# Ordering of the transposed-adjacency buffer reuse in the diffuse and message phases of a three-phase graph kernel

A Trainium2 kernel in raw Bass, reviewed for correctness before it was run.

## The reference

~~~python
import numpy as np
import jax
import jax.numpy as jnp
def _softmax(x, axis=-1):
    return jax.nn.softmax(x, axis=axis)
def _gelu(x):
    return jax.nn.gelu(x, approximate=True)
def _silu(x):
    return jax.nn.silu(x)
def _sigmoid(x):
    return jax.nn.sigmoid(x)
def _layernorm(x, axis=-1, eps=1e-05):
    m = jnp.mean(x, axis=axis, keepdims=True)
    v = jnp.var(x, axis=axis, keepdims=True)
    return (x - m) / jnp.sqrt(v + eps)
def _scatter_add(tgt, idx, src, axis=0):
    return tgt.at[idx].add(src)
def _segment_sum(src, seg, n):
    return jax.ops.segment_sum(src, seg, n)
kernel_name = 'mk_adj_preln_d2_adj_r2_2fbaab'
def setup_inputs(seed: int=0):
    np.random.seed(seed)
    _w = jnp.asarray
    def _rec_inputs():
        import jax
        import jax.numpy as jnp
        _gk = jax.random.key(seed)
        x = -0.0005207 + 1.001 * jax.random.normal(jax.random.fold_in(_gk, 1), (4096, 128), jnp.float32)
        _a = jax.random.bernoulli(jax.random.fold_in(_gk, 2), 0.00390625, (4096, 4096))
        _a = jnp.logical_or(_a, jnp.swapaxes(_a, -1, -2))
        _a = jnp.logical_or(_a, jnp.eye(4096, dtype=bool))
        _af = _a.astype(jnp.float32)
        _af = _af * jax.random.uniform(jax.random.fold_in(_gk, 3), (4096, 4096), jnp.float32, 0.05, 5.41998)
        adj = _af
        return (x, adj)
    x, adj = _rec_inputs()
    def _L0_gnn_setup():
        import jax, jax.numpy as jnp
        import numpy as np
        N = 4096
        C = 128
        key = jax.random.key(seed)
        k1, k2, k3 = jax.random.split(key, 3)
        x = jax.random.normal(k1, (N, C), dtype=jnp.float32)
        evals = jax.random.uniform(k2, (N,), dtype=jnp.float32)
        evecs = jax.random.normal(k3, (N, N), dtype=jnp.float32)
        t = jnp.ones((1,), dtype=jnp.float32)
        return {'x': x, 'evals': evals, 'evecs': evecs, 't': t}
    _L0_gnn_all = _L0_gnn_setup()
    _L0_gnn_in = {k: v for k, v in _L0_gnn_all.items() if k in ('evals', 't')}
    del _L0_gnn_all
    def _L1_gnn_setup():
        import jax, jax.numpy as jnp
        import numpy as np
        N = 4096
        D = 128
        CUTOFF = 1.0
        MU = 1.0
        SIGMA = 0.5
        def sensitivity(r, mu, sigma):
            return jnp.exp(-(1.0 / r - 1.0 / mu) ** 2 / (2.0 * sigma * sigma))
        key = jax.random.key(seed)
        k_z, k_d, k_w = jax.random.split(key, 3)
        z = jax.random.normal(k_z, (N, D), dtype=jnp.float32)
        dist_matrix = jax.random.uniform(k_d, (N, N), dtype=jnp.float32) * 2.0 + 0.05
        W = jax.random.normal(k_w, (D, D), dtype=jnp.float32)
        B = jnp.zeros((D,), dtype=jnp.float32)
        return {'z': z, 'dist_matrix': dist_matrix, 'W': W, 'B': B}
    _L1_gnn_all = _L1_gnn_setup()
    _L1_gnn_in = {k: v for k, v in _L1_gnn_all.items() if k in ('W', 'B')}
    del _L1_gnn_all
    return {'x': x, 'adj': adj, 'L0_gnn_evals': _L0_gnn_in['evals'], 'L0_gnn_t': _L0_gnn_in['t'], 'L1_gnn_W': _L1_gnn_in['W'], 'L1_gnn_B': _L1_gnn_in['B']}
def reference(x, adj, L0_gnn_evals, L0_gnn_t, L1_gnn_W, L1_gnn_B):
    import jax
    import jax.numpy as jnp
    def _L0_gnn_ref(x, evals, evecs, t):
        import jax, jax.numpy as jnp
        import numpy as np
        N = 4096
        C = 128
        t_eff = jnp.clip(t[0], 1e-08, None)
        x_spec = jnp.einsum('nk,nc->kc', evecs, x)
        coefs = jnp.exp(-evals * t_eff)[:, None]
        out = jnp.einsum('nk,kc->nc', evecs, coefs * x_spec)
        return out
    def _L1_gnn_ref(z, dist_matrix, W, B):
        import jax, jax.numpy as jnp
        import numpy as np
        N = 4096
        D = 128
        CUTOFF = 1.0
        MU = 1.0
        SIGMA = 0.5
        def sensitivity(r, mu, sigma):
            return jnp.exp(-(1.0 / r - 1.0 / mu) ** 2 / (2.0 * sigma * sigma))
        msg = z @ W + B
        sens = sensitivity(dist_matrix, MU, SIGMA)
        weights = jnp.where(dist_matrix < CUTOFF, sens, 0.0)
        return weights @ msg
    h = jnp.maximum(_layernorm(x, axis=-1), 0.0)
    x = x + _L0_gnn_ref(h, L0_gnn_evals, adj, L0_gnn_t)
    h = jnp.maximum(_layernorm(x, axis=-1), 0.0)
    x = x + _L1_gnn_ref(h, adj, L1_gnn_W, L1_gnn_B)
    return x
_drawn_inputs = setup_inputs
def setup_inputs(seed=0):
    import zlib
    import numpy as np
    out = dict(_drawn_inputs(seed))
    spreads = {'L1_gnn_B': (0.0, 0.8)}
    factors = {'L1_gnn_W': 8.0}
    for name, (base, spread) in spreads.items():
        noise = np.random.default_rng([zlib.crc32(name.encode()), seed]).standard_normal(out[name].shape)
        drawn = base * np.exp(spread * noise) if base else spread * noise
        out[name] = jnp.asarray(drawn.astype(out[name].dtype))
    for name, factor in factors.items():
        out[name] = (out[name] * factor).astype(out[name].dtype)
    return out
~~~

## The kernel before

This version failed with a data race:

~~~text
RaceCondition: Single-core race (core 0)
WRITE(adj_t) without proper synchronization with prior op READ(adj_t) which is DVE instruction #289, but this WRITE is only synchronized with DVE instructions through #288.
Prior Instruction I-2263 : DVE TensorScalarPtr wait:S[inv_done]>=33 out=[dt.float32@work_set+4096:[[16384, 128], [1, 1024]]] in=[dt.float32@adj_t_set+1024:[[8192, 128], [1, 1024]], 1, dt.float32@work_set+12288:[[16384, 128], [1, 1024]]] op0=AluOpType.subtract reverse0=False op1=AluOpType.mult reverse1=False apply_transpose=False is_tensor_scalar_addr=False is_scalar_tensor_tensor=True is_tensor_tensor_scan=False negate_second_output=False  update:S[z_done]++1
Current Instruction I-2276 : DVE StreamTranspose wait:S[mag_done]>=33 out=[dt.float32@adj_t_set+1024:[[8192, 128], [1, 1024]]] in=[dt.float32@unit_set+8256:[[16384, 128], [32, 2], [256, 16], [1, 32]]]  update:S[diffuse_turned]++1
~~~

~~~python
import concourse.bass as bass
from concourse import mybir
from contextlib import ExitStack
def adjacency_diffusion_message_kernel(nc: bass.Bass, x_in: bass.AP, adj: bass.AP, evals: bass.AP, t_in: bass.AP,
                                       w_in: bass.AP, b_in: bass.AP, out: bass.AP):
    fp32 = mybir.dt.float32
    ALU = mybir.AluOpType
    ACT = mybir.ActivationFunctionType
    P = 128
    N, C = x_in.shape
    BLOCKS = 4
    ROWS = BLOCKS * P
    TILES = 8
    COLS = TILES * P
    CHUNKS = N // ROWS
    STRIPS = N // COLS
    UNITS = CHUNKS * STRIPS
    BODY = 8
    BODIES = UNITS // BODY
    SPECTRUM, DIFFUSE, MESSAGE, DRAIN = range(4)
    N_W = {SPECTRUM: 2, DIFFUSE: 2, MESSAGE: 4}
    FIRST_W = {SPECTRUM: 0, DIFFUSE: 2, MESSAGE: 4}
    STORED = FIRST_W[MESSAGE]
    GROUPS = TILES // 2
    QUADS = 4
    B32 = 32
    R_BLOCKS = ROWS // B32
    RING = 4
    LOADS = UNITS // RING
    MSG_LAG = 4
    EPS = 1e-5
    T_MIN = 1e-8
    R_TINY = float(2.0 ** -30)
    SIGN_OFF = 0x7FFFFFFF
    assert N_W[SPECTRUM] == N_W[DIFFUSE] == FIRST_W[DIFFUSE] == 2 and TILES * B32 * QUADS == COLS
    assert STORED == N_W[SPECTRUM] + N_W[DIFFUSE] and STORED + N_W[MESSAGE] == TILES
    adj_full = adj.rearrange("(n b p) (k c) -> n k p b c", b=BLOCKS, p=P, c=COLS)
    adj_quads = adj.rearrange("(n r i) (k q c) -> n k q i r c", r=R_BLOCKS, i=B32, q=QUADS, c=COLS // QUADS)
    ev_quads = evals.rearrange("(k q t j) -> k t q j", q=QUADS, t=TILES, j=B32)
    x_chunks = x_in.rearrange("(n b p) c -> n p b c", b=BLOCKS, p=P)
    out_chunks = out.rearrange("(n b p) c -> n p b c", b=BLOCKS, p=P)
    w_dram = nc.dram_tensor("weights_t", [CHUNKS, STRIPS, P, STORED, ROWS], fp32).ap()
    ctx = ExitStack()
    with ctx:
        def sb(name, shape):
            return ctx.enter_context(nc.sbuf_tensor(name, shape, fp32))
        def sem(name):
            return ctx.enter_context(nc.semaphore(name))
        unit = sb("unit", [P, RING, BLOCKS * COLS])
        unit_full = unit[:, :, :].rearrange("p r (b c) -> p r b c", b=BLOCKS)
        unit_quads = unit[:, :, :].rearrange("p r (b c) -> p r b c", b=R_BLOCKS)
        MSG_COLS = N_W[MESSAGE] * B32
        E_PART = R_BLOCKS * MSG_COLS
        unit_msg = unit[:, :, 0:E_PART].rearrange("p r (b c) -> p r b c", b=R_BLOCKS)
        w_back = unit[:, :, E_PART:E_PART + STORED * ROWS].rearrange("p r (t n) -> p r t n", t=STORED)
        x = sb("x", [P, CHUNKS, BLOCKS, C])
        h = sb("h", [P, CHUNKS, BLOCKS, C])
        msg = h[:, :, :, :].rearrange("p n b c -> p (n b) c")
        adj_t = sb("adj_t", [P, 2, TILES, ROWS])
        work = sb("work", [P, 4, RING * 2 * ROWS])
        s = work[:, 0, :].rearrange("p (t c) -> p t c", c=C)
        def ring(first, n_quarters):
            return work[:, first:first + n_quarters, :].rearrange("p a (r n) -> p (a r) n", n=ROWS * N_W[MESSAGE]
                                                                  if n_quarters == 2 else 2 * ROWS)
        stage = work[:, 2, 0:2 * 2 * ROWS].rearrange("p (r n) -> p r n", r=2)
        mag = {SPECTRUM: ring(1, 1), DIFFUSE: ring(1, 1), MESSAGE: ring(0, 2)}
        weight = {SPECTRUM: ring(3, 1), DIFFUSE: ring(3, 1), MESSAGE: ring(2, 2)}
        spec_t = sb("spec_t", [P, TILES, P])
        acc_t = sb("acc_t", [P, ROWS])
        h2 = sb("h2", [P, BLOCKS, C])
        h2_t = sb("h2_t", [P, TILES, P])
        ident = sb("ident", [P, P])
        w_sb = sb("w_sb", [C, C])
        b_sb = sb("b_sb", [P, C])
        ev_rows = sb("ev_rows", [N // P, P])
        t_sb = sb("t_sb", [P, 1])
        t_neg = sb("t_neg", [P, 1])
        coef = sb("coef", [P, N // P])
        bn = sb("bn", [P, 2, BLOCKS, 6])
        mv = sb("mv", [P, 2, BLOCKS, 2])
        ln_var = sb("ln_var", [P, 2, BLOCKS])
        rstd0 = sb("rstd0", [P, 2, BLOCKS])
        newton = sb("newton", [P, 2, BLOCKS])
        rstd = sb("rstd", [P, 2, BLOCKS])
        eps_sb = sb("eps_sb", [P, 1])
        tiny_sb = sb("tiny_sb", [P, 1])
        ps = ctx.enter_context(nc.psum_tensor("ps", [P, 8, 512], fp32))
        x_here = [sem(f"x_here{c}") for c in range(CHUNKS)]
        small_here = sem("small_here")
        ident_ready = sem("ident_ready")
        eps_ready = sem("eps_ready")
        t_ready = sem("t_ready")
        ev_transposed = sem("ev_transposed")
        coef_ready = sem("coef_ready")
        unit_here = [sem(f"unit_here{i}") for i in range(RING)]
        spectrum_used = sem("spectrum_used")
        turned = sem("turned")
        copied = sem("copied")
        diffuse_turned = sem("diffuse_turned")
        message_turned = sem("message_turned")
        mag_done = sem("mag_done")
        ln_done = sem("ln_done")
        inv_done = sem("inv_done")
        z_done = sem("z_done")
        sq_done = sem("sq_done")
        exp_done = sem("exp_done")
        weight_done = sem("weight_done")
        w_stored = [sem(f"w_stored{i}") for i in range(RING)]
        w_here = [sem(f"w_here{i}") for i in range(RING)]
        spec_copied = sem("spec_copied")
        spec_turned = sem("spec_turned")
        s_ready = sem("s_ready")
        diffuse_done = sem("diffuse_done")
        message_done = sem("message_done")
        acc_copied = sem("acc_copied")
        acc_turned = sem("acc_turned")
        x1_ready = sem("x1_ready")
        bn_done = sem("bn_done")
        mv_done = sem("mv_done")
        lnvar_done = sem("lnvar_done")
        rstd0_done = sem("rstd0_done")
        nr1_done = sem("nr1_done")
        nr2_done = sem("nr2_done")
        nr3_done = sem("nr3_done")
        rstd_done = sem("rstd_done")
        centred_done = sem("centred_done")
        h_ready = sem("h_ready")
        h2_turned = sem("h2_turned")
        h2t_ready = sem("h2t_ready")
        msg_summed = sem("msg_summed")
        msg_ready = sem("msg_ready")
        out_ready = sem("out_ready")
        out_stored = sem("out_stored")
        def bodies(eng, phase, period, periods=BODY):
            for j in range(periods):
                period(phase, 0, True, j)
            if phase != DRAIN:
                with eng.Fori(1, BODIES) as b:
                    for j in range(BODY):
                        period(phase, b, False, j)
        def count(phase, b, j):
            return phase * UNITS + BODY * b + j
        def late(phase, first, j, lag):
            return phase - 1 if first and j < lag else phase
        def tails(phase, b, first, j):
            found = [(phase, 2 * b, j - 4)] if phase != DRAIN else []
            if not first:
                found += [(phase, 2 * (b - 1), j + 4), (phase, 2 * (b - 1) + 1, j)]
            elif phase > 0:
                found += [(phase - 1, CHUNKS - 2, j + 4), (phase - 1, CHUNKS - 1, j)]
            return [f for f in found if f[0] in (DIFFUSE, MESSAGE) and f[2] >= 1]
        def ended_strip(phase, b, first):
            if phase == SPECTRUM and not first:
                return b - 1
            if phase == DIFFUSE and first:
                return STRIPS - 1
            return None
        def w_tiles(phase):
            first_tile = FIRST_W[DIFFUSE] if phase == DIFFUSE else 0
            return slice(first_tile, first_tile + N_W[phase])
        def from_adj(ph):
            return adj_t[:, :, w_tiles(ph), :].rearrange("p s t n -> p s (t n)")
        unit_tiles = unit[:, :, :].rearrange("p r (bq t j) -> p r t bq j", t=TILES, j=B32)
        def strip_of(phase, b, first, j, step):
            return b - 1 if not first else BODIES - 1
        def parity(j, step):
            return 1 if step == j else 0
        def tail_bank(phase, chunk_parity):
            return chunk_parity + (2 if phase == DIFFUSE else 0)
        block = ctx.enter_context(nc.Block())
        @block.sync
        def _(sp):
            def period(phase, b, first, j):
                g = count(phase, b, j)
                u = BODY * b + j
                slot = j % RING
                if phase != DRAIN:
                    old = late(phase, first, j, RING)
                    if old == SPECTRUM:
                        sp.wait_ge(spectrum_used, g - RING + 1)
                        sp.wait_ge(z_done, g - RING + 1)
                    elif old == DIFFUSE:
                        sp.wait_ge(diffuse_turned, GROUPS * (g - RING - UNITS) + GROUPS)
                    elif old == MESSAGE:
                        sp.wait_ge(message_turned, u - RING + 1)
                    if phase == SPECTRUM:
                        sp.dma_start(unit_full[:, slot], adj_full[j, b]).then_inc(unit_here[slot], 16)
                    else:
                        for q in range(QUADS):
                            src = adj_quads[2 * b + j // STRIPS, j % STRIPS, q]
                            dst = unit_quads if phase == DIFFUSE else unit_msg
                            if phase == MESSAGE:
                                src = src[:, :, STORED * B32:TILES * B32]
                            sp.dma_start(dst[q * B32:(q + 1) * B32, slot], src).then_inc(unit_here[slot], 16)
                if late(phase, first, j, BODY) == SPECTRUM:
                    bb = BODIES - 1 if first else b - 1
                    sp.wait_ge(copied, BODY * bb + j + 1)
                    sp.dma_start(w_dram[j, bb][:, 0:N_W[SPECTRUM], :],
                                 stage[:, j % 2].rearrange("p (t n) -> p t n", n=ROWS)).then_inc(w_stored[j % RING], 16)
                if late(phase, first, j, 7) == DIFFUSE:
                    jj = (j - 7) % BODY
                    bb = b if j >= 7 else (BODIES - 1 if first else b - 1)
                    f = FIRST_W[DIFFUSE]
                    sp.wait_ge(weight_done, count(DIFFUSE, bb, jj) + 1)
                    sp.dma_start(w_dram[2 * bb + jj // STRIPS, jj % STRIPS][:, f:f + N_W[DIFFUSE], :],
                                 weight[DIFFUSE][:, jj % RING].rearrange("p (t n) -> p t n", n=ROWS))\
                        .then_inc(w_stored[jj % RING], 16)
                if late(phase, first, j, 4) == MESSAGE:
                    jj = (j - 4) % BODY
                    bb = b if j >= 4 else (BODIES - 1 if first else b - 1)
                    v = BODY * bb + jj
                    sp.wait_ge(x_here[0], 16)
                    sp.wait_ge(w_stored[jj % RING], 16 * (LOADS + BODY // RING * bb + jj // RING + 1))
                    if phase == MESSAGE and first and j == 4:
                        for i in range(RING):
                            sp.wait_ge(w_stored[i], 16 * LOADS)
                    if late(phase, first, j, 4 + RING) == MESSAGE:
                        sp.wait_ge(message_done, v - RING + 1)
                    sp.dma_start(w_back[:, jj % RING],
                                 w_dram[2 * bb + jj // STRIPS, jj % STRIPS]).then_inc(w_here[jj % RING], 16)
            sp.dma_start(x[:, 0], x_chunks[0]).then_inc(x_here[0], 16)
            sp.dma_start(unit_full[:, 0], adj_full[0, 0]).then_inc(unit_here[0], 16)
            sp.dma_start(x[:, 1], x_chunks[1]).then_inc(x_here[1], 16)
            for j in range(1, BODY):
                period(SPECTRUM, 0, True, j)
                if j + 1 < CHUNKS:
                    sp.dma_start(x[:, j + 1], x_chunks[j + 1]).then_inc(x_here[j + 1], 16)
            with sp.Fori(1, BODIES) as b:
                for j in range(BODY):
                    period(SPECTRUM, b, False, j)
            bodies(sp, DIFFUSE, period)
            bodies(sp, MESSAGE, period)
            bodies(sp, DRAIN, period, 4)
        @block.gpsimd
        def _(pool):
            nc.gpsimd.memset(tiny_sb[:, :], R_TINY).then_inc(eps_ready, 1)
            nc.gpsimd.memset(eps_sb[:, :], EPS).then_inc(eps_ready, 1)
            nc.gpsimd.memset(ident[:, :], 0.0).then_inc(ident_ready, 1)
            pool.wait_ge(ident_ready, 1)
            nc.gpsimd.affine_select(out=ident[:, :], in_=ident[:, :], compare_op=ALU.not_equal, fill=1.0, base=0,
                                    pattern=[[-1, P]], channel_multiplier=1).then_inc(ident_ready, 1)
        @block.scalar
        def _(act):
            def copy_unit(phase, b, first, j):
                if late(phase, first, j, 4) != SPECTRUM:
                    return
                jj = (j - 4) % BODY
                bb = b if j >= 4 else (BODIES - 1 if first else b - 1)
                if not (phase == SPECTRUM and first and j < 6):
                    old = (j - 6) % BODY
                    ob = b if j >= 6 else (BODIES - 1 if first else b - 1)
                    act.wait_ge(w_stored[old % RING], 16 * (BODY // RING * ob + old // RING + 1))
                act.wait_ge(turned, BODY * bb + jj + 1)
                bank, n = 4 + 2 * (jj % 2), N_W[SPECTRUM]
                nc.scalar.activation(stage[:, jj % 2], ps[:, bank:bank + n, :].rearrange("p t n -> p (t n)"),
                                     ACT.Copy).then_inc(copied, 1)
            def mag_unit(phase, b, first, j):
                u = BODY * b + j
                act.wait_ge(diffuse_turned, GROUPS * u + FIRST_W[DIFFUSE] // 2 + 1)
                act.wait_ge(weight_done, UNITS + u - RING + 1)
                nc.scalar.activation(mag[DIFFUSE][:, j % RING], from_adj(DIFFUSE)[:, j % 2],
                                     ACT.Abs).then_inc(mag_done, 1)
            def ln_unit(phase, b, first, j):
                ph = late(phase, first, j, 1)
                if ph not in (SPECTRUM, DIFFUSE, MESSAGE):
                    return
                g = count(phase, b, j) - 1
                slot = (j - 1) % RING
                act.wait_ge(mag_done, g + 1)
                old = late(phase, first, j, 1 + RING)
                bb = b if j >= 1 + RING else (b - 1 if not first else BODIES - 1)
                loads = BODY // RING * bb + ((j - 1 - RING) % BODY) // RING + 1
                if old == SPECTRUM:
                    act.wait_ge(turned, g - RING + 1)
                elif old == DIFFUSE and ph == DIFFUSE:
                    act.wait_ge(w_stored[slot], 16 * (LOADS + loads))
                elif old == DIFFUSE and j == 1:
                    for i in (2, 3):
                        act.wait_ge(w_stored[i], 16 * LOADS)
                elif old == DIFFUSE and j in (3, 4):
                    for i in (2 * (j - 3), 2 * (j - 3) + 1):
                        act.wait_ge(w_stored[i], 16 * 2 * LOADS)
                elif old == MESSAGE:
                    act.wait_ge(message_done, g - RING - MESSAGE * UNITS + 1)
                nc.scalar.activation(weight[ph][:, slot], mag[ph][:, slot], ACT.Ln,
                                     bias=tiny_sb[:, :]).then_inc(ln_done, 1)
            def square_unit(phase, b, first, j):
                ph = late(phase, first, j, 2)
                if ph not in (SPECTRUM, DIFFUSE, MESSAGE):
                    return
                g = count(phase, b, j) - 2
                slot = (j - 2) % RING
                act.wait_ge(z_done, g + 1)
                nc.scalar.activation(weight[ph][:, slot], mag[ph][:, slot], ACT.Square).then_inc(sq_done, 1)
            def inv_unit(phase, b, first, j):
                ph = late(phase, first, j, 1)
                if ph not in (SPECTRUM, DIFFUSE, MESSAGE):
                    return
                g = count(phase, b, j) - 1
                slot = (j - 1) % RING
                act.wait_ge(ln_done, g + 1)
                nc.scalar.activation(weight[ph][:, slot], weight[ph][:, slot], ACT.Exp,
                                     scale=-1.0).then_inc(inv_done, 1)
            def exp_unit(phase, b, first, j):
                ph = late(phase, first, j, 2)
                if ph not in (SPECTRUM, DIFFUSE, MESSAGE):
                    return
                g = count(phase, b, j) - 2
                slot = (j - 2) % RING
                act.wait_ge(sq_done, g + 1)
                nc.scalar.activation(weight[ph][:, slot], weight[ph][:, slot], ACT.Exp,
                                     scale=-2.0).then_inc(exp_done, 1)
            def rstd_start(n, par):
                act.wait_ge(mv_done, n + 1)
                if not isinstance(n, int) or n >= 2:
                    act.wait_ge(rstd_done, n - 1)
                nc.scalar.activation(ln_var[:, par], mv[:, par, :, 1], ACT.Ln,
                                     bias=eps_sb[:, :]).then_inc(lnvar_done, 1)
                act.wait_ge(lnvar_done, n + 1)
                nc.scalar.activation(rstd0[:, par], ln_var[:, par], ACT.Exp, scale=-0.5).then_inc(rstd0_done, 1)
            def period(phase, b, first, j):
                strip = ended_strip(phase, b, first)
                if strip is not None and j == 0:
                    act.wait_ge(spectrum_used, BODY * (strip + 1))
                    nc.scalar.activation(spec_t[:, :, :].rearrange("p t (q j) -> p q t j", q=QUADS),
                                         ps[:, 0:2, :].rearrange("p a (q t j) -> p (a q) t j", q=2, t=TILES),
                                         ACT.Copy).then_inc(spec_copied, 1)
                for ph, chunk, step in tails(phase, b, first, j):
                    n = chunk + (CHUNKS if ph == MESSAGE else 0)
                    if (ph, step) in ((DIFFUSE, 1), (MESSAGE, 4)):
                        par = parity(j, step)
                        if ph == DIFFUSE:
                            act.wait_ge(diffuse_done, GROUPS * STRIPS * (chunk + 1))
                        else:
                            act.wait_ge(message_done, STRIPS * (chunk + 1))
                        act.wait_ge(acc_turned, n)
                        nc.scalar.activation(acc_t[:, :], ps[:, par, :], ACT.Copy).then_inc(acc_copied, 1)
                    if (ph, step) == (DIFFUSE, 4):
                        par = parity(j, step)
                        act.wait_ge(h2_turned, chunk + 1)
                        nc.scalar.activation(
                            h2_t[:, :, :].rearrange("p t (a q j) -> p a q t j", a=2, q=2)[:, par],
                            ps[:, tail_bank(ph, par), :].rearrange("p (q t j) -> p q t j", q=2, t=TILES), ACT.Relu).then_inc(h2t_ready, 1)
                    if (ph, step) == (MESSAGE, 6):
                        act.wait_ge(out_ready, chunk + 1)
                        act.dma_start(out_chunks[chunk], x[:, chunk]).then_inc(out_stored, 16)
                copy_unit(phase, b, first, j)
                ln_unit(phase, b, first, j)
                square_unit(phase, b, first, j)
                inv_unit(phase, b, first, j)
                exp_unit(phase, b, first, j)
                if phase == DIFFUSE:
                    mag_unit(phase, b, first, j)
                for ph, chunk, step in tails(phase, b, first, j):
                    if (ph, step) == (DIFFUSE, 2):
                        rstd_start(CHUNKS + chunk, parity(j, step))
                if phase == SPECTRUM and first and j + 2 < CHUNKS:
                    rstd_start(j + 2, j % 2)
            for k in range(STRIPS):
                act.dma_start(ev_rows[k * TILES:(k + 1) * TILES, :].rearrange("t (q j) -> t q j", q=QUADS),
                              ev_quads[k]).then_inc(small_here, 16)
            act.dma_start(t_sb[:, :], t_in.partition_broadcast(P)).then_inc(small_here, 16)
            act.dma_start(w_sb[:, :], w_in).then_inc(small_here, 16)
            act.dma_start(b_sb[:, :], b_in.partition_broadcast(P)).then_inc(small_here, 16)
            nc.scalar.preload_act_table_set("natural_log_exp_and_others")
            act.wait_ge(eps_ready, 2)
            rstd_start(0, 0)
            act.wait_ge(ev_transposed, 1)
            act.wait_ge(t_ready, 1)
            nc.scalar.activation(coef[:, :], ps[:, 2, 0:N // P], ACT.Exp, scale=t_neg[:, :]).then_inc(coef_ready, 1)
            rstd_start(1, 1)
            bodies(act, SPECTRUM, period)
            bodies(act, DIFFUSE, period)
            bodies(act, MESSAGE, period)
            bodies(act, DRAIN, period, 7)
            act.wait_ge(out_stored, 16 * CHUNKS)
        @block.vector
        def _(dve):
            def diffuse_turn(b, first, j, q):
                u = BODY * b + j
                if q == 0:
                    dve.wait_ge(unit_here[j % RING],
                                16 * (LOADS + QUADS * (BODY // RING * b + j // RING + 1)))
                if not (first and j < 2):
                    dve.wait_ge(diffuse_done, GROUPS * (u - 2) + q + 1)
                if q * 2 == FIRST_W[DIFFUSE] and not (first and j < 2):
                    dve.wait_ge(mag_done, UNITS + u - 1)
                src = unit_quads[:, j % RING, :, 2 * q * B32:(2 * q + 2) * B32].rearrange("p r (t i) -> p t r i", t=2)
                dst = adj_t[:, j % 2, 2 * q:2 * q + 2, :].rearrange("p t (r i) -> p t r i", i=B32)
                nc.vector.transpose(dst, src).then_inc(diffuse_turned, 1)
            def message_turn(b, first, j):
                dve.wait_ge(unit_here[j % RING],
                            16 * (LOADS + QUADS * (LOADS + BODY // RING * b + j // RING + 1)))
                if first and j < 2:
                    dve.wait_ge(diffuse_done, GROUPS * (UNITS - 1 + j))
                for q in range(N_W[MESSAGE] // 2):
                    src = unit_msg[:, j % RING, :, 2 * q * B32:(2 * q + 2) * B32]\
                        .rearrange("p r (t i) -> p t r i", t=2)
                    dst = adj_t[:, j % 2, 2 * q:2 * q + 2, :].rearrange("p t (r i) -> p t r i", i=B32)
                    last = nc.vector.transpose(dst, src)
                last.then_inc(message_turned, 1)
            def mag_unit(phase, b, first, j):
                u = BODY * b + j
                dst = mag[phase][:, j % RING]
                if not (phase == SPECTRUM and first and j < RING):
                    dve.wait_ge(weight_done, count(phase, b, j) - RING + 1)
                if phase == SPECTRUM:
                    dve.wait_ge(unit_here[j % RING], 16 * (BODY // RING * b + j // RING + 1))
                    dst = dst.rearrange("p (t bq j) -> p t bq j", t=N_W[SPECTRUM], j=B32)
                    src = unit_tiles[:, j % RING, 0:N_W[SPECTRUM]]
                else:
                    dve.wait_ge(message_turned, u + 1)
                    if first and j == 0:
                        dve.wait_ge(diffuse_done, GROUPS * UNITS)
                    src = from_adj(phase)[:, j % 2]
                nc.vector.tensor_scalar(dst.bitcast(mybir.dt.int32), src.bitcast(mybir.dt.int32), SIGN_OFF, None,
                                        ALU.bitwise_and).then_inc(mag_done, 1)
            def z_unit(phase, b, first, j):
                ph = late(phase, first, j, 1)
                if ph not in (SPECTRUM, DIFFUSE, MESSAGE):
                    return
                g, slot = count(phase, b, j) - 1, (j - 1) % RING
                dve.wait_ge(inv_done, g + 1)
                if ph == SPECTRUM:
                    rows = [(unit_tiles[:, slot, t],
                             *(buf[ph][:, slot, t * ROWS:(t + 1) * ROWS].rearrange("p (bq j) -> p bq j", j=B32)
                               for buf in (mag, weight))) for t in range(N_W[SPECTRUM])]
                else:
                    rows = [(from_adj(ph)[:, (j - 1) % 2], mag[ph][:, slot], weight[ph][:, slot])]
                for r, z, inv in rows:
                    last = nc.vector.scalar_tensor_tensor(out=z, in0=r, scalar=1.0, in1=inv, op0=ALU.subtract,
                                                          op1=ALU.mult)
                last.then_inc(z_done, 1)
            def mask_unit(phase, b, first, j):
                ph = late(phase, first, j, 3)
                if ph not in (SPECTRUM, DIFFUSE, MESSAGE):
                    return
                g, slot = count(phase, b, j) - 3, (j - 3) % RING
                dve.wait_ge(exp_done, g + 1)
                nc.vector.scalar_tensor_tensor(out=weight[ph][:, slot], in0=mag[ph][:, slot], scalar=0.0,
                                               in1=weight[ph][:, slot], op0=ALU.is_lt,
                                               op1=ALU.mult).then_inc(weight_done, 1)
            def ln_stats(n, par, rows):
                nc.vector.memset(newton[:, par, 1:2], 0.0)
                for i in range(BLOCKS):
                    last = nc.vector.bn_stats(bn[:, par, i], rows[:, i])
                last.then_inc(bn_done, 1)
                dve.wait_ge(bn_done, n + 1)
                nc.vector.memset(newton[:, par, 0:1], 0.0)
                for i in range(BLOCKS):
                    last = nc.vector.bn_aggr(mv[:, par, i], bn[:, par, i])
                last.then_inc(mv_done, 1)
            def ln_apply(n, par, rows, centred):
                dve.wait_ge(rstd0_done, n + 1)
                nc.vector.tensor_tensor(newton[:, par], rstd0[:, par], rstd0[:, par], ALU.mult).then_inc(nr1_done, 1)
                dve.wait_ge(nr1_done, n + 1)
                nc.vector.scalar_tensor_tensor(out=newton[:, par], in0=mv[:, par, :, 1], scalar=EPS,
                                               in1=newton[:, par], op0=ALU.add, op1=ALU.mult).then_inc(nr2_done, 1)
                dve.wait_ge(nr2_done, n + 1)
                nc.vector.tensor_scalar(newton[:, par], newton[:, par], -0.5, 1.5, ALU.mult, ALU.add)\
                    .then_inc(nr3_done, 1)
                dve.wait_ge(nr3_done, n + 1)
                nc.vector.tensor_tensor(rstd[:, par], newton[:, par], rstd0[:, par], ALU.mult).then_inc(rstd_done, 1)
                dve.wait_ge(rstd_done, n + 1)
                for i in range(BLOCKS):
                    last = nc.vector.tensor_scalar(centred[:, i], rows[:, i], mv[:, par, i, 0:1],
                                                   rstd[:, par, i:i + 1], ALU.subtract, ALU.mult)
                last.then_inc(centred_done, 1)
            def ln_x_stats(c):
                dve.wait_ge(x_here[c], 16)
                ln_stats(c, c % 2, x[:, c])
            def ln_x_apply(c):
                ln_apply(c, c % 2, x[:, c], h[:, c])
                dve.wait_ge(centred_done, c + 1)
                nc.vector.tensor_scalar(h[:, c], h[:, c], 0.0, None, ALU.max).then_inc(h_ready, 1)
            def period(phase, b, first, j):
                strip = ended_strip(phase, b, first)
                if strip is not None and j == 2:
                    dve.wait_ge(spec_turned, strip + 1)
                    dve.wait_ge(coef_ready, 1)
                    nc.vector.tensor_tensor(
                        s[:, bass.ds(strip * TILES, TILES), :],
                        ps[:, 2:4, :].rearrange("p a (t c) -> p (a t) c", c=C),
                        coef[:, bass.ds(strip * TILES, TILES)].unsqueeze(2).broadcast_to([P, TILES, C]),
                        ALU.mult).then_inc(s_ready, 1)
                for ph, chunk, step in tails(phase, b, first, j):
                    par = parity(j, step)
                    bank = ps[:, tail_bank(ph, par), :].rearrange("p (b c) -> p b c", c=C)
                    if (ph, step) == (DIFFUSE, 2):
                        dve.wait_ge(acc_turned, chunk + 1)
                        nc.vector.tensor_tensor(x[:, chunk], x[:, chunk], bank, ALU.add).then_inc(x1_ready, 1)
                        dve.wait_ge(x1_ready, chunk + 1)
                        ln_stats(CHUNKS + chunk, par, x[:, chunk])
                    if (ph, step) == (DIFFUSE, 3):
                        dve.wait_ge(h2_turned, chunk)
                        ln_apply(CHUNKS + chunk, par, x[:, chunk], h2)
                    if (ph, step, par) == (DIFFUSE, 5, 1):
                        k = strip_of(phase, b, first, j, step)
                        dve.wait_ge(msg_summed, k + 1)
                        nc.vector.tensor_tensor(msg[:, bass.ds(k * TILES, TILES), :],
                                                ps[:, 4:6, :].rearrange("p a (t c) -> p (a t) c", c=C),
                                                b_sb[:, :].unsqueeze(1).broadcast_to([P, TILES, C]),
                                                ALU.add).then_inc(msg_ready, 1)
                    if (ph, step) == (MESSAGE, 5):
                        dve.wait_ge(acc_turned, CHUNKS + chunk + 1)
                        nc.vector.tensor_tensor(x[:, chunk], x[:, chunk], bank, ALU.add).then_inc(out_ready, 1)
                if phase == DIFFUSE:
                    diffuse_turn(b, first, j, 0)
                    diffuse_turn(b, first, j, 1)
                    z_unit(phase, b, first, j)
                    diffuse_turn(b, first, j, 2)
                    mask_unit(phase, b, first, j)
                    diffuse_turn(b, first, j, 3)
                    return
                if phase == MESSAGE:
                    message_turn(b, first, j)
                mask_unit(phase, b, first, j)
                if phase != DRAIN:
                    mag_unit(phase, b, first, j)
                if phase == SPECTRUM and first and j + 1 < CHUNKS:
                    ln_x_apply(j + 1)
                z_unit(phase, b, first, j)
                if phase == SPECTRUM and first and j + 2 < CHUNKS:
                    ln_x_stats(j + 2)
            ln_x_stats(0)
            ln_x_stats(1)
            ln_x_apply(0)
            dve.wait_ge(small_here, 16 * (STRIPS + 3))
            nc.vector.tensor_scalar(t_neg[:, :], t_sb[:, :], T_MIN, -1.0, ALU.max, ALU.mult).then_inc(t_ready, 1)
            bodies(dve, SPECTRUM, period)
            bodies(dve, DIFFUSE, period)
            bodies(dve, MESSAGE, period)
            bodies(dve, DRAIN, period, 7)
        @block.tensor
        def _(pe):
            def turn_unit(phase, b, first, j):
                if late(phase, first, j, 4) != SPECTRUM:
                    return
                jj = (j - 4) % BODY
                bb = b if j >= 4 else (BODIES - 1 if first else b - 1)
                pe.wait_ge(weight_done, BODY * bb + jj + 1)
                if not (phase == SPECTRUM and first and j < 6):
                    pe.wait_ge(copied, BODY * bb + jj - 1)
                for t in range(N_W[SPECTRUM]):
                    for i in range(BLOCKS):
                        at = t * ROWS + i * P
                        last = nc.tensor.transpose(ps[:, 4 + 2 * (jj % 2) + t, i * P:(i + 1) * P],
                                                   weight[SPECTRUM][:, jj % RING, at:at + P], ident[:, :])
                last.then_inc(turned, 1)
            def spectrum_period(phase, b, first, j):
                pe.wait_ge(unit_here[j % RING], 16 * (BODY // RING * b + j // RING + 1))
                turn_unit(phase, b, first, j)
                if first:
                    pe.wait_ge(h_ready, j + 1)
                elif j == 0:
                    pe.wait_ge(spec_copied, b)
                for i in range(BLOCKS):
                    for half in range(2):
                        last = nc.tensor.matmul(ps[:, half, :], h[:, j, i, :],
                                                unit_full[:, j % RING, i, half * 512:(half + 1) * 512],
                                                start=(j == 0 and i == 0), stop=(j == BODY - 1 and i == BLOCKS - 1))
                last.then_inc(spectrum_used, 1)
                strip_tail(phase, b, first, j)
            def strip_tail(phase, b, first, j):
                strip = ended_strip(phase, b, first)
                if strip is None or j != 1:
                    return
                pe.wait_ge(spec_copied, strip + 1)
                pe.wait_ge(coef_ready, 1)
                for t in range(TILES):
                    last = nc.tensor.transpose(ps[:, 2 + t // 4, (t % 4) * P:(t % 4 + 1) * P],
                                               spec_t[:, t, :], ident[:, :])
                last.then_inc(spec_turned, 1)
            def diffuse_sum(b, first, j, q):
                u = BODY * b + j
                strip = j % STRIPS
                acc = j // STRIPS
                pe.wait_ge(diffuse_turned, GROUPS * u + q + 1)
                if q == 0 and first and j == 0:
                    pe.wait_ge(spec_copied, STRIPS)
                if q == 0 and first and j < STRIPS:
                    pe.wait_ge(s_ready, strip + 1)
                if q == 0 and strip == 0 and not first:
                    pe.wait_ge(acc_copied, 2 * b + acc - 1)
                for t in range(2):
                    tile = 2 * q + t
                    last = nc.tensor.matmul(ps[:, acc, :], s[:, strip * TILES + tile, :], adj_t[:, j % 2, tile, :],
                                            start=(strip == 0 and tile == 0),
                                            stop=(strip == STRIPS - 1 and tile == TILES - 1))
                last.then_inc(diffuse_done, 1)
            def turn_acc(ph, chunk, bank):
                n = chunk + (CHUNKS if ph == MESSAGE else 0)
                pe.wait_ge(acc_copied, n + 1)
                for i in range(BLOCKS):
                    last = nc.tensor.transpose(ps[:, bank, i * P:(i + 1) * P], acc_t[:, i * P:(i + 1) * P],
                                               ident[:, :])
                last.then_inc(acc_turned, 1)
            def chunk_tails(phase, b, first, j):
                for ph, chunk, step in tails(phase, b, first, j):
                    par = parity(j, step)
                    bank = tail_bank(ph, par)
                    if (ph, step) == (DIFFUSE, 1):
                        if first and ph == phase:
                            pe.wait_ge(s_ready, STRIPS)
                        turn_acc(ph, chunk, bank)
                    if (ph, step) == (DIFFUSE, 3):
                        pe.wait_ge(centred_done, CHUNKS + chunk + 1)
                        for i in range(BLOCKS):
                            last = nc.tensor.transpose(ps[:, bank, i * P:(i + 1) * P], h2[:, i], ident[:, :])
                        last.then_inc(h2_turned, 1)
                    if (ph, step, par) == (DIFFUSE, 4, 1):
                        k = strip_of(phase, b, first, j, step)
                        pe.wait_ge(h2t_ready, chunk + 1)
                        if ph == phase and first:
                            pe.wait_ge(copied, UNITS)
                        for t in range(TILES):
                            last = nc.tensor.matmul(ps[:, 4 + t // 4, (t % 4) * P:(t % 4 + 1) * P],
                                                    h2_t[:, t, :],
                                                    w_sb[:, :], start=True, stop=True)
                        last.then_inc(msg_summed, 1)
                    if (ph, step) == (MESSAGE, 4):
                        turn_acc(ph, chunk, bank)
            def diffuse_period(phase, b, first, j):
                turn_unit(phase, b, first, j)
                for q in range(GROUPS):
                    diffuse_sum(b, first, j, q)
                    if q == 1:
                        strip_tail(phase, b, first, j)
                        chunk_tails(phase, b, first, j)
            def message_sum(phase, b, first, j):
                ph = late(phase, first, j, MSG_LAG)
                if ph != MESSAGE:
                    return
                g = count(phase, b, j) - MSG_LAG
                jj = (j - MSG_LAG) % BODY
                bb = b if j >= MSG_LAG else (BODIES - 1 if first else b - 1)
                strip, acc, slot = jj % STRIPS, jj // STRIPS, jj % RING
                if strip == 0:
                    if first and phase == MESSAGE:
                        pe.wait_ge(acc_copied, CHUNKS - 1)
                    else:
                        pe.wait_ge(acc_copied, CHUNKS)
                if first and phase == MESSAGE:
                    pe.wait_ge(msg_ready, strip + 1)
                pe.wait_ge(w_here[slot], 16 * (BODY // RING * bb + jj // RING + 1))
                for t in range(STORED):
                    nc.tensor.matmul(ps[:, acc, :], msg[:, strip * TILES + t, :], w_back[:, slot, t, :],
                                     start=(strip == 0 and t == 0), stop=False)
                pe.wait_ge(weight_done, g + 1)
                for t in range(STORED, TILES):
                    last = nc.tensor.matmul(ps[:, acc, :], msg[:, strip * TILES + t, :],
                                            weight[MESSAGE][:, slot, (t - STORED) * ROWS:(t - STORED + 1) * ROWS],
                                            start=False, stop=(strip == STRIPS - 1 and t == TILES - 1))
                last.then_inc(message_done, 1)
            def message_period(phase, b, first, j):
                message_sum(phase, b, first, j)
                chunk_tails(phase, b, first, j)
            def drain_period(phase, b, first, j):
                message_sum(phase, b, first, j)
                chunk_tails(phase, b, first, j)
            pe.wait_ge(ident_ready, 2)
            pe.wait_ge(small_here, 16 * (STRIPS + 3))
            nc.tensor.transpose(ps[:, 2, 0:N // P], ev_rows[:, :], ident[0:N // P, 0:N // P])\
                .then_inc(ev_transposed, 1)
            bodies(pe, SPECTRUM, spectrum_period)
            bodies(pe, DIFFUSE, diffuse_period)
            bodies(pe, MESSAGE, message_period)
            bodies(pe, DRAIN, drain_period, 7)
_INS = ["x", "adj", "L0_gnn_evals", "L0_gnn_t", "L1_gnn_W", "L1_gnn_B"]
def kernel(**inputs):
    import numpy as _np
    import concourse.bacc as _bacc
    from concourse import mybir as _mybir
    from concourse.bass_utils import run_bass_kernel_spmd as _run
    nc = _bacc.Bacc("TRN2", target_bir_lowering=False, num_devices=1)
    arrays, args = {}, []
    for name in _INS:
        a = _np.ascontiguousarray(inputs[name])
        arrays[f"in_{name}_dram"] = a
        args.append(nc.dram_tensor(f"in_{name}_dram", a.shape, _mybir.dt.from_np(a.dtype), kind="ExternalInput").ap())
    rows, cols = arrays["in_x_dram"].shape
    out = nc.dram_tensor("out_dram", (rows, cols), _mybir.dt.float32, kind="ExternalOutput").ap()
    adjacency_diffusion_message_kernel(nc, *args, out)
    r = _run(nc, [arrays], core_ids=[0])
    return r.results[0]["out_dram"]
~~~

## The change

The kernel streams the adjacency three times: a spectral sum, a diffusion sum and a message sum. Message weights for some tiles are computed during each pass by a pipelined chain (magnitude, reciprocal through Ln and Exp, z, square, exp, mask). The double-buffered `adj_t` is read by the magnitude step and again by the z step, so its next transpose must follow both. The change makes the diffuse transpose wait on `z_done` instead of `mag_done`, and gives the message transpose a matching `z_done` wait, so each half is overwritten only after the z of two units earlier.

~~~diff
--- before.py
+++ after.py
@@ -383,17 +383,18 @@
                                 16 * (LOADS + QUADS * (BODY // RING * b + j // RING + 1)))
                 if not (first and j < 2):
                     dve.wait_ge(diffuse_done, GROUPS * (u - 2) + q + 1)
                 if q * 2 == FIRST_W[DIFFUSE] and not (first and j < 2):
-                    dve.wait_ge(mag_done, UNITS + u - 1)
+                    dve.wait_ge(z_done, UNITS + u - 1)
                 src = unit_quads[:, j % RING, :, 2 * q * B32:(2 * q + 2) * B32].rearrange("p r (t i) -> p t r i", t=2)
                 dst = adj_t[:, j % 2, 2 * q:2 * q + 2, :].rearrange("p t (r i) -> p t r i", i=B32)
                 nc.vector.transpose(dst, src).then_inc(diffuse_turned, 1)
             def message_turn(b, first, j):
                 dve.wait_ge(unit_here[j % RING],
                             16 * (LOADS + QUADS * (LOADS + BODY // RING * b + j // RING + 1)))
                 if first and j < 2:
                     dve.wait_ge(diffuse_done, GROUPS * (UNITS - 1 + j))
+                dve.wait_ge(z_done, 2 * UNITS + BODY * b + j - 1)
                 for q in range(N_W[MESSAGE] // 2):
                     src = unit_msg[:, j % RING, :, 2 * q * B32:(2 * q + 2) * B32]\
                         .rearrange("p r (t i) -> p t r i", t=2)
                     dst = adj_t[:, j % 2, 2 * q:2 * q + 2, :].rearrange("p t (r i) -> p t r i", i=B32)
~~~

## The check

The check is the build for the chip, then a run in the instruction-level simulator with its race detector on. The run must end, and the outputs must be finite and agree with the reference within bounds. The ways it can end:

A. it passes
B. a data race: two accesses to the same memory (SBUF, PSUM or DRAM) that nothing orders, a PSUM bank conflict among them
C. a semaphore race: a wait that different increments can meet, or an increment or clear that is not ordered with a wait and can change what the wait sees
D. deadlock or hang: instructions wait on each other for ever, whether the build finds the cycle, the simulator stops, or the run times out
E. NaN or inf turns up in an output or on the way
F. wrong values: finite, but they differ from the reference by more than the check allows
G. a read of memory that was never written or still holds another tile's data, or an access out of bounds
H. the build refuses the kernel: no space, an operand or instruction that the hardware rules do not allow, or a check of the builder such as low-precision accumulation
I. the chip stops the program with an error

## The review, before the run

Constants used below: UNITS=32, BODY=8, BODIES=4, RING=4, GROUPS=4.

**`adj_t`, diffuse.** Unit u, q=1 overwrites tiles 2–3, last read by z(u-2) on VectorE, Abs(u-2) on ScalarE and the matmuls of u-2.
- `dve.wait_ge(z_done, UNITS + u - 1)` is the exact count after z of g=32+u-2. That z runs in the previous VectorE period, so the wait cannot block itself.
- z waited for `inv_done`, which followed Ln, which waited for `mag_done`; Abs is therefore covered transitively.
- PE is covered by `diffuse_done >= 4(u-2)+q+1`. The reported pair (u=0 z, u=2 transpose, now `z_done>=33`) is closed.

**`adj_t`, message.** `2 * UNITS + BODY * b + j - 1` needs z of g=64+u-2.
- At u=0 this is 63, reached in diffuse period 31. At u=1 it is 64, reached by z(63) in message period 0.
- PE reads are covered by `GROUPS * (UNITS - 1 + j)`, which is 124 and then 128.

**`unit` ring.** SyncE waits on `spectrum_used` and `z_done`, then `diffuse_turned`, then `message_turned`. `w_back` uses columns 2048–4095 and does not overlap `unit_msg`. Safe.

**`work` reuse at the message boundary.**
- Magnitude slots 0–1 lie over `s`; j=0 waits `diffuse_done>=128`.
- Slots 2–3 lie over the diffuse magnitudes of units 28–31; `weight_done>=63` and `>=64` cover them.
- Weight slot 0 lies over `stage` (`w_stored[2..3]>=128`). Slots 2–3 wait for 256.
- ScalarE message period 4 needs SyncE period 6, which needs only VectorE period 2. No cycle.

**PSUM.** Diffuse banks 0/1 are guarded by `acc_copied`.
- Message tails reuse the accumulator bank. PE's preceding `weight_done` wait orders VectorE's add before the next accumulation starts.
- The `copied>=UNITS` guard on banks 4–5 never fires, because odd chunks appear only in later bodies. `h2t_ready` follows copy(30) on ScalarE, so the order holds.

**`w_stored`.** SPECTRUM unit 30 and DIFFUSE unit 2 both raise slot 2. The next wait is 144, which needs both, and DIFFUSE 6 is issued only after it. Safe.

**Numerics and shapes.** r=0 gives z=-2^30, exp underflows to 0, and nothing becomes NaN. Tile layouts agree between `spec_t`, `h2_t` and the 32×32 transposes.

**`mag_done`, the least trusted place.** It is the one semaphore incremented by two engines: VectorE for SPECTRUM, ScalarE for DIFFUSE, VectorE again for MESSAGE.
- The first handover is ordered: ScalarE's first Abs follows `diffuse_turned` and its own `mag_done>=32`.
- At the second handover, ScalarE's Abs(31) should raise it to 64 and VectorE's message magnitude 0 to 65.
- Before magnitude 0, VectorE waits on `unit_here`, `diffuse_done` 124 and 128, `z_done>=63`, `exp_done>=62`, `weight_done>=61` and `message_turned>=1`.
- exp(61) runs in ScalarE period 31, immediately before `mag_unit(31)`. z(63), which would imply Abs(31), comes after `mag_unit` in VectorE's message period 0.
- PE's `diffuse_done` 128 brings nothing of Abs(31) either: its period-31 tail waits only on `centred_done`.

Nothing therefore orders the two increments. ScalarE's `act.wait_ge(mag_done, g + 1)` for g=63 asks for 64. 63 plus VectorE's increment meets it while Abs(31) is still in flight, and Ln then reads that magnitude.

By timing, Abs (about 1.1 µs) should finish before VectorE's mask plus a 2048-column magnitude. Values would then likely be right, and only an order-based check would object. Magnitude 1 is safe, since `z_done>=64` precedes it. The old run stopped at diffuse unit 2 and never reached this boundary.

Chances: A 39, B 9, C 43, D 3, E 1, F 3, G 1, H 1, I 0.

Forecast: C

## The result

The version failed with a semaphore race.

~~~text
SemaphoreRace: DVE (I-2772) increments semaphore 123:mag_done from 64 to 65 and is not ordered after Activation (I-1592)'s wait for it >= 64, which can be met by Activation (I-1586) (incremented it to 64) and also by this update: on hardware the wait may pass after either.
~~~

## The repair

A later version passed the same check. Against the failing version:

~~~diff
--- before.py
+++ after.py
@@ -99,6 +99,7 @@
         diffuse_turned = sem("diffuse_turned")
         message_turned = sem("message_turned")
         mag_done = sem("mag_done")
+        abs_done = sem("abs_done")
         ln_done = sem("ln_done")
         inv_done = sem("inv_done")
         z_done = sem("z_done")
@@ -259,14 +260,19 @@
                 act.wait_ge(diffuse_turned, GROUPS * u + FIRST_W[DIFFUSE] // 2 + 1)
                 act.wait_ge(weight_done, UNITS + u - RING + 1)
                 nc.scalar.activation(mag[DIFFUSE][:, j % RING], from_adj(DIFFUSE)[:, j % 2],
-                                     ACT.Abs).then_inc(mag_done, 1)
+                                     ACT.Abs).then_inc(abs_done, 1)
             def ln_unit(phase, b, first, j):
                 ph = late(phase, first, j, 1)
                 if ph not in (SPECTRUM, DIFFUSE, MESSAGE):
                     return
                 g = count(phase, b, j) - 1
                 slot = (j - 1) % RING
-                act.wait_ge(mag_done, g + 1)
+                if ph == SPECTRUM:
+                    act.wait_ge(mag_done, g + 1)
+                elif ph == DIFFUSE:
+                    act.wait_ge(abs_done, g - UNITS + 1)
+                else:
+                    act.wait_ge(mag_done, g - UNITS + 1)
                 old = late(phase, first, j, 1 + RING)
                 bb = b if j >= 1 + RING else (b - 1 if not first else BODIES - 1)
                 loads = BODY // RING * bb + ((j - 1 - RING) % BODY) // RING + 1
~~~

## Which parts matter

Each of these was run through the same check:

- only the part of the repair at lines 102 to 102 (from `ln_done = sem("ln_done")`) of the failing version: failed with a semaphore race, as before
- the repair without its part at lines 262 to 262 (from `ACT.Abs).then_inc(mag_done, 1)`) of the failing version: deadlocked ("DeadlockException: Deadlock detected! / simulate(): machine quiescent with 25 timeline(s) still parked — deadlock: /   core 0 I-1267: parked on SemWait { wait: SyncWait { sync_type: semaphore, id: 124, ant_name: Some("abs_done"), wait_mode: sem_ge_imm, wait_value: Some(1), wait_reg: None }, receive_overhead_ns: 4 }")
- the repair without its part at lines 269 to 269 (from `act.wait_ge(mag_done, g + 1)`) of the failing version: deadlocked ("DeadlockException: Deadlock detected! / simulate(): machine quiescent with 25 timeline(s) still parked — deadlock: /   core 0 I-1267: parked on SemWait { wait: SyncWait { sync_type: semaphore, id: 123, ant_name: Some("mag_done"), wait_mode: sem_ge_imm, wait_value: Some(33), wait_reg: None }, receive_overhead_ns: 4 }")

## Why

`mag_done` is a counter raised by two engines. In SPECTRUM, VectorE raises it 32 times in `mag_unit`. In DIFFUSE, ScalarE raises it 32 times with `ACT.Abs).then_inc(mag_done, 1)`. In MESSAGE, VectorE takes over again with `ALU.bitwise_and).then_inc(mag_done, 1)`. ScalarE's `act.wait_ge(mag_done, g + 1)` treats the value as a count of units in order, whichever engine did the work.

The values in the message fix the trips.
- The wait for 64 is `ln_unit` with g = 63. That is `count(MESSAGE, 0, 0) - 1`, the Ln of the last DIFFUSE unit, issued in MESSAGE period 0.
- The increment to 64 is the Abs of DIFFUSE unit 31, since 32 + 32 = 64.
- The increment from 64 to 65 is VectorE's magnitude of MESSAGE unit 0.

Nothing makes VectorE's increment follow the Abs or the wait. Before it, VectorE waits for `z_done` 63, `exp_done` 62, `weight_done` 61, `diffuse_done` 124 and 128, a fresh `unit_here`, and its own `message_turned`. In ScalarE's DIFFUSE period 31, Exp for g = 61 and the reciprocal for g = 62 come before `mag_unit(phase, b, first, j)`. So those counts can be reached without Abs 31. z(63) would imply Abs 31, but VectorE's MESSAGE period calls `z_unit` after `mag_unit`. With `mag_done` at 63, either engine's increment brings it to 64, which is the ambiguity the tool reports.

The first handover is ordered. ScalarE passes its own wait for 32 (g = 31) in DIFFUSE period 0 before its first Abs raises the counter.

The repair gives each engine its own counter. Abs raises `abs_done`, and the DIFFUSE Ln waits for `g - UNITS + 1`, that is 1 to 32. `mag_done` is then raised by VectorE alone: 1 to 32 in SPECTRUM and 33 to 64 in MESSAGE. The MESSAGE wait `g - UNITS + 1` runs from 33 to 64 to match. Only Abs 31 can bring `abs_done` to 32, so the ambiguity is removed, not hidden.

The runs of parts show that the increment and the waits must move together.
- The declaration alone changes nothing.
- With Abs still on `mag_done`, nothing in the program raises `abs_done`. ScalarE parks at the wait for 1, the Ln of g = 32 in DIFFUSE period 1.
- With the old wait kept, the same Ln asks `mag_done` for 33, but SPECTRUM left it at 32. ScalarE's Ln is in DIFFUSE period 1. The next increment is VectorE's, in MESSAGE period 0, after every DIFFUSE period in VectorE's code. VectorE's z(32), in its DIFFUSE period 1, needs the `inv_done` that ScalarE raises only after that Ln. VectorE therefore waits for ScalarE, and ScalarE for VectorE.

The `z_done` waits of the change have nothing to do with this fault. They stand unaltered in the passing version, and the earlier data race on `adj_t` is no longer reported. The two-engine counter was already in the version before, whose run stopped at the `adj_t` race with a transpose waiting for `mag_done` 33, that is DIFFUSE unit 2.

Not settled: whether a VectorE wait for `mag_done` 64 before its first MESSAGE magnitude would also satisfy the check (not run).

## On a chip

Harm is possible in principle but looks unlikely, and no run shows it: in the simulated run Abs raised the counter to 64 first. If VectorE's increment came first, Ln 63 could start before Abs 31 had signalled completion; both run on ScalarE, and by the code the Relu into `h2_t` sits between them. The Trainium skill's page "VectorE: DVE Perf Modes" measures stale reads between consecutive VectorE operations without a semaphore, and finds that one operation in between removes them; that it carries over to this ScalarE case is an inference.

## The review in hindsight

The review named the cause and the letter. The deciding step was to list every semaphore that two engines raise, and then check each handover separately. It found the first ordered and the second not, by placing exp(61) before `mag_unit(31)` on ScalarE and z(63) after `mag_unit` on VectorE. Its arithmetic of "63 plus VectorE's increment" agrees with the tool's message.

There are two weaknesses. Having derived that nothing orders the two increments, it still gave A 39 against C 43, after arguing that timing would probably keep the values right. The detector judges order, not timing, so the timing argument should have carried little weight. It also said that the wait can be met "while Abs(31) is still in flight" and that Ln then reads the magnitude, without noting that Abs and Ln share ScalarE with a Relu between them. That bears on chip harm, not on the verdict.

## What to carry to other kernels

When one semaphore is raised by different engines in different phases, check at each handover whether anything orders the new engine's first increment after the old engine's last increment, or after the last wait that the old engine's increments should meet. A likely timing is no such order; the detector rejected this wait although the right increment came first in the run. One counter per incrementing engine removed the ambiguity here, but the increment and every wait's count must move together, since moving only one of them deadlocked here. When a race that stopped the run early is repaired, review the later phases as if they had never run.
